# A change to a kernel

A Trainium2 kernel in raw Bass. Each change is traced through the code before it is run; then its result is given, and at the end why.

## The inputs

From the reference program:

~~~python
kernel_name = 'mk_metaformer_d2_conv_nchw768_r4_e2e7c2'
~~~

The reference program's inputs, by name, type and shape:

~~~text
x: float32 [16, 192, 16, 16]
L0_conv_Wg: float32 [16, 192, 192]
L0_conv_bg: float32 [16, 192]
L0_ffn_gate_w: float32 [192, 8]
L0_ffn_w_up: float32 [8, 192, 768]
L0_ffn_b_up: float32 [8, 768]
L0_ffn_w_down: float32 [8, 768, 192]
L0_ffn_b_down: float32 [8, 192]
L1_conv_Wq: float32 [192, 192]
L1_conv_Wk: float32 [192, 192]
L1_conv_Wv: float32 [192, 192]
L1_conv_Wb: float32 [192, 12]
L1_conv_Wo: float32 [192, 192]
L1_ffn_Wg: float32 [192, 8]
L1_ffn_W1: float32 [8, 192, 768]
L1_ffn_b1: float32 [8, 768]
L1_ffn_W2: float32 [8, 768, 192]
L1_ffn_b2: float32 [8, 192]
~~~

## The kernel

This version passes the check below. Parts that the changes do not touch are left out, as marked.

~~~python
from contextlib import ExitStack
import concourse.bass as bass
from concourse import mybir
F32 = mybir.dt.float32
I32 = mybir.dt.int32
U32 = mybir.dt.uint32
ALU = mybir.AluOpType
ACT = mybir.ActivationFunctionType
AX_X = mybir.AxisListType.X
P = 128
def spread(ap, axis, n):
    wide = ap.unsqueeze(axis)
    shape = list(wide.shape)
    shape[axis] = n
    return wide.broadcast_to(shape)
def repeat(eng, trips, body):
    body(0)
# ... lines 18 to 23 stand in the diff
    return not isinstance(i, int)
class Order:
    def __init__(self, eng, sem):
        self.eng, self.sem, self.base, self.k, self.it, self.per = eng, sem, 0, 0, 0, 0
    def mark(self, ins):
        ins.then_inc(self.sem, 1)
        self.k += 1
        return ins
    def wait(self):
        self.eng.wait_ge(self.sem, self.it * self.per + (self.base + self.k))
    def trip(self, i, per):
        self.it, self.per, self.k = i, per, 0
    def end_trip(self):
        assert self.k == self.per, f"the body leaves {self.k} marks"
    def leave(self, trips):
        self.base, self.k, self.it, self.per = self.base + self.per * trips, 0, 0, 0
def metaformer(nc, x, conv_w, conv_b, moe_args, delta_args, out, stages=9):
    B, C, H, W = x.shape
    L = H * W
    T = B * L
    NT = T // P
    CK = C // 2
    NG = conv_w.shape[0]
    GS = 4
    E = moe_args[0][0].shape[1]
    FF = moe_args[0][1].shape[2]
    FK = FF // P
    FH = FF // 2
    SLOT_TILES = 2 * NT + E
# ... lines 53 to 55 left out
    with ExitStack() as top:
        def sb(name, shape, dt=F32, ctx=top):
            return ctx.enter_context(nc.sbuf_tensor(name, shape, dt))
        def ps(name, shape, dt=F32, ctx=top):
            return ctx.enter_context(nc.psum_tensor(name, shape, dt))
        def sem(name):
            return top.enter_context(nc.semaphore(name))
# ... lines 63 to 66 left out
        res = sb("res", [P, NT, C])
        ident = sb("ident", [P, P])
        ones = sb("ones", [P, P])
        before = sb("before", [P, P])
# ... lines 71 to 74 left out
        lane_no = sb("lane_no", [P, 1])
        eps = {e: sb(f"eps{n}", [P, 1]) for n, e in enumerate((1e-5, 1e-6))}
        mu_var = sb("mu_var", [P, NT, 2])
        rstd = sb("rstd", [P, NT])
        bn = sb("bn", [P, GS, 6])
        aggr = sb("aggr", [P, GS, 2])
        fence = sb("fence", [P, 1])
        const_pool = sem("const_pool")
        with ExitStack() as c, nc.Block() as block:
            iota_i = sb("iota_i", [P, P], I32, c)
            @block.gpsimd
            def _(pool):
# ... lines 87 to 95 left out
                order.mark(pool.affine_select(out=ident[:], in_=ident[:], compare_op=ALU.not_equal, fill=1.0,
                                              base=0, pattern=[[-1, P]], channel_multiplier=1))
                order.mark(pool.affine_select(out=before[:], in_=before[:], compare_op=ALU.is_gt, fill=0.0,
                                              base=0, pattern=[[1, P]], channel_multiplier=-1))
                for dst, n, step, mult in ((expert_no, E, 1, 0), (tile_no, LISTED, 1, 0), (lane_no, 1, 0, 1)):
                    order.mark(pool.iota(iota_i[:, 0:n], pattern=[[step, n]], base=0, channel_multiplier=mult))
# ... lines 102 to 137 stand in the diff
            best = sb(nm("best"), [P, NT, 1], ctx=ctx)
            pick = sb(nm("pick"), [P, NT, 2, E], ctx=ctx)
            rank = sb(nm("rank"), [P, NT, 2], ctx=ctx)
            prob = sb(nm("prob"), [P, NT, 2], ctx=ctx)
# ... lines 142 to 149 stand in the diff
                idx = sb(nm("idx"), [P, Q, 8], U32, ctx=rc)
                idf = sb(nm("idf"), [P, Q, 2], ctx=rc)
                taken = sb(nm("taken"), [P, Q, E], ctx=rc)
                carry = sb(nm("carry"), [P, Q + 1, E], ctx=rc)
# ... lines 154 to 160 stand in the diff
                tilesi = sb(nm("tilesi"), [P, E], I32, ctx=rc)
                tiles = sb(nm("tiles"), [P, E], ctx=rc)
                upto = sb(nm("upto"), [P, E], ctx=rc)
                base = sb(nm("base"), [P, E], ctx=rc)
                wide = sb(nm("wide"), [P, NT * 2, E], ctx=rc)
                past = sb(nm("past"), [P, LISTED, E], ctx=rc)
                skipped = sb(nm("skipped"), [P, LISTED, E], ctx=rc)
                lf = sb(nm("lf"), [P, 4, LISTED], ctx=rc)
# ... lines 169 to 182 stand in the diff
                        sp.dma_start(gate[:], gate_w.rearrange("(k c) e -> c k e", k=2)).then_inc(gate_in, 16)
# ... lines 184 to 216 stand in the diff
                        act.activation(ex[:], ex[:], ACT.Exp).then_inc(exp_done, 1)
# ... lines 218 to 225 stand in the diff
                                        pool.indirect_dma_start(
                                            expert_rows, bass.IndirectOffsetOnAxis(row[:, u, q, k:k + 1], 0),
                                            xn[:, u, q, :], None).then_inc(scattered[u], 16)
                        repeat(pool, TRIPS, body)
                        pool.wait_ge(pad_ready, 1)
# ... lines 231 to 258 stand in the diff
                                    order.mark(v.max(top8[:, q, :], lg[:, q, :]))
                                order.wait()
                                order.mark(v.tensor_copy(best[:, group, :], top8[:, :, 0:1]))
                                for q in range(Q):
                                    order.mark(v.max_index(idx[:, q, :], top8[:, q, :], lg[:, q, :]))
                                order.wait()
                                order.mark(v.tensor_copy(idf[:], idx[:, :, 0:2]))
                                order.wait()
                                chosen = pick[:, group, :, :]
                                order.mark(v.tensor_tensor(
# ... lines 269 to 275 stand in the diff
                                order.wait()
                                for q in range(Q):
                                    ins = v.tensor_tensor(carry[:, q + 1, :], carry[:, q, :], taken[:, q, :], ALU.add)
                                    ins.then_inc(carried, 1)
                                    v.wait_ge(carried, g * Q + (q + 1))
                                v.nop().then_inc(carry_ready, 1)
# ... lines 282 to 285 left out
                                order.wait()
                                order.mark(v.tensor_reduce(rank[:, group, :], mine[:], AX_X, ALU.add))
                                order.wait()
                                order.mark(v.scalar_tensor_tensor(rowf[:], idf[:], float(REGION), rank[:, group, :],
                                                                  ALU.mult, ALU.add))
                                order.wait()
# ... lines 292 to 298 stand in the diff
                            order.wait()
                        v.tensor_tensor(ex[:], logits[:], best[:].broadcast_to([P, NT, E]),
                                        ALU.subtract).then_inc(exp_in, 1)
# ... lines 302 to 328 left out
                        v.wait_ge(exp_done, 1)
                        step(v.tensor_reduce(den[:], ex[:], AX_X, ALU.add))
                        step(v.reciprocal(den[:], den[:]))
# ... lines 332 to 337 stand in the diff
                h = sb(nm("h"), [P, 2, FF], ctx=tc)
                hT = sb(nm("hT"), [P, 2, FK, P], ctx=tc)
# ... lines 340 to 349 left out
                TRIPS = SLOT_TILES // 2
                rows_of_tiles = expert_rows.rearrange("(t p) c -> t p c", p=P)
                out_tiles = slot_out.rearrange("(t p) c -> t p c", p=P)
                with nc.Block() as block:
                    @block.sync
                    def _(sp):
                        def load(tile, u):
                            r = sp.value_load(listed[0:1, 1, bass.ds(tile, 1)], min_val=0, max_val=E * REGION // P - 1)
                            sp.dma_start(xt[:, u, :], rows_of_tiles[bass.ds(r, 1), :, :].rearrange("t p c -> (t p) c")).then_inc(x_in[u], 16)
                        for u in range(2):
                            load(u, u)
                        def body(i):
                            for u in range(2):
                                sp.wait_ge(xT_psum, i * 2 + (u + 1))
                                load(i * 2 + (u + 2), u)
# ... lines 365 to 368 left out
                    def _(pe):
# ... lines 370 to 421 left out
                        def body(i):
                            for u in range(2):
                                turn(i * 2 + (u + 1), 1 - u)
                                hidden(i * 2 + (u + 1), 1 - u)
                        repeat(act, TRIPS, body)
                    @block.vector
                    def _(v):
# ... lines 429 to 443 left out
                    def _(pool):
                        def body(i):
                            for u in range(2):
                                pool.wait_ge(y_ready, i * 2 + (u + 1))
                                pool.dma_start(out_tiles[bass.ds(i * 2 + u, 1), :, :].rearrange("t p c -> (t p) c"), y[:, u, :]).then_inc(y_out[u], 16)
                        repeat(pool, TRIPS, body)
                        for u in range(2):
# ... lines 451 to 479 stand in the diff
                                v.scalar_tensor_tensor(one(res, i * 4 + u), got[:, u, 0, :], prob[:, at, 0], one(res, i * 4 + u),
                                                       ALU.mult, ALU.add).then_inc(half_added, 1)
# ... lines 482 to 488 stand in the diff
            D = C // NH
            K = 16
            HB = P // (L // K)
            HALVES = B // HB
            HT = NT // HALVES
# ... lines 494 to 500 stand in the diff
            area1 = sb("area1", [P, 2 * K * P * 2 // 2], ctx=ctx)
            tT = area1[0:CK, :].rearrange("c (k t) -> c k t", k=2)
# ... lines 503 to 509 left out
            wqT = sb("wqT", [CK, 2, P, X], ctx=ctx)
            AREA3 = max(4 * 8 * CK + 8 * C, 4 * HB * X + 8 * C + 4 * C + 16 * CK)
            area3 = sb("area3", [P, AREA3], ctx=ctx)
            k_blk = area3[0:CK, 0:4 * 8 * CK].rearrange("c (u k p m) -> c u k p m", u=2, k=2, p=8)
            kq_out = area3[:, 4 * 8 * CK:4 * 8 * CK + 8 * C].rearrange("p (u g c) -> p u g c", u=2, g=4)
            at = 0
# ... lines 516 to 530 left out
            bank = ps("bank", [P, 8, 512], ctx=ctx)
            kq_rows = dram("kq_rows", [HALVES, P // 4, P, C])
# ... lines 533 to 539 stand in the diff
            S = {s: sem(s) for s in names}
            yk_in = [sem(f"yk_in{u}") for u in range(2)]
            uo_out = [sem(f"uo_out{u}") for u in range(2)]
            kk_out = [sem(f"kk_out{u}_") for u in range(2)]
            heads_of = lambda ap: ap.rearrange("p (h d) -> p h d", d=D)
            heads = lambda ap: ap.rearrange("p t (h d) -> p t h d", d=D)
            with nc.Block() as block:
                @block.gpsimd
                def _(pool):
# ... lines 549 to 554 left out
                    pool.affine_select(out=blocks[:], in_=blocks[:], compare_op=ALU.is_ge, fill=0.0, base=D - 1,
                                       pattern=[[D, HC], [0, D]], channel_multiplier=-1).then_inc(S["d_blocks"], 1)
                    pool.wait_ge(S["d_blocks"], 1)
                    with pool.Fori(0, HALVES) as hb:
                        for c in range(16):
                            u = c % 2
# ... lines 561 to 566 stand in the diff
                @block.sync
                def _(sp):
# ... lines 569 to 575 left out
                    with sp.Fori(0, HALVES) as hb:
# ... lines 577 to 599 left out
                        def load(n, u):
                            for j in range(4):
                                sp.dma_start(yk[32 * j:32 * j + 32, u, :, :],
                                             chunk_in[j, bass.ds(n, 1), :, :, :].rearrange("o x b c -> (o x) b c")).then_inc(yk_in[u], 16)
# ... lines 604 to 626 left out
                def _(pe):
                    pe.wait_ge(S["d_weights"], 16 * 5)
                    with pe.Fori(0, HALVES) as hb:
# ... lines 630 to 649 left out
                        for t in range(K):
                            if t < 2:
                                pe.wait_ge(S["beta_copied"], hb * K + K)
                            else:
                                pe.wait_ge(S["kq_copied"], hb * K + (t - 1))
                            for x in range(2):
                                for k in range(2):
                                    lo = (1 - x) * C + k * CK
                                    last = pe.transpose(bank[0:CK, 6 + t % 2, (2 * x + k) * P:(2 * x + k + 1) * P], qkv[:, t, lo:lo + CK], ident[:])
# ... lines 659 to 665 stand in the diff
                                pe.wait_ge(S["kk_copied"], hb * 8 + (c // 2 - 1))
                            for g in range(2):
                                for j in range(4):
# ... lines 669 to 721 left out
                def _(act):
                    with act.Fori(0, HALVES) as hb:
# ... lines 724 to 752 left out
                        with act.Fori(0, NCH // 2) as i:
                            for u in range(2):
                                act.wait_ge(S["half_open"], hb + 1)
                                act.wait_ge(S["wq_free"], hb * (NCH + 2) + (i * 2 + (u + 1)))
                                act.activation(wq_n[:, u, :, :, :], wqT[:].rearrange("c k (b n) x -> c k b n x", n=NCH)[:, :, :, bass.ds(i * 2 + u, 1), :].rearrange("c k b o x -> c k b (o x)"),
                                               ACT.Copy).then_inc(S["wq_ready"], 1)
# ... lines 759 to 770 stand in the diff
                        v.wait_ge(S["half_open"], hb + 1)
                        for g in range(4):
# ... lines 773 to 793 left out
                        v.tensor_tensor(heads(qkv[:, :, 0:2 * C]), heads(qkv[:, :, 0:2 * C]), spread(ss[:], 3, D), ALU.mult).then_inc(S["norms"], 1)
                        v.wait_ge(S["gates"], hb + 1)
                        v.wait_ge(S["norms"], hb * 2 + 2)
                        order.mark(v.tensor_tensor(heads(z[:, :, 0, :]), heads(qkv[:, :, 2 * C:3 * C]), spread(beta[:], 3, D), ALU.mult))
                        order.mark(v.tensor_tensor(heads(z[:, :, 1, :]), heads(qkv[:, :, C:2 * C]), spread(beta[:], 3, D), ALU.mult))
                        for c in range(16):
                            u = c % 2
                            v.wait_ge(S["kq_copied"], hb * K + K)
# ... lines 802 to 810 stand in the diff
                            for f in range(2):
                                pr = tmp[:, 0:C * i].rearrange("p (h x j) -> p h x j", h=NH, x=D)
# ... lines 813 to 826 left out
                        def chunks(i):
                            for u in range(2):
# ... lines 829 to 831 left out
                                for s in range(2):
                                    at = slice(64 * s, 64 * s + 64)
# ... lines 834 to 853 left out
                        v.nop().then_inc(S["o_ready"], 1)
                        for j in range(HT):
                            v.wait_ge(S["y_psum_d"], hb * HT + (j + 1))
# ... lines 857 to 864 stand in the diff
                eng.dma_start(w1[0:CK, k, :, :], up[:, k * CK:(k + 1) * CK, :].rearrange("e c f -> c e f")).then_inc(done, 16)
            eng.dma_start(w1[CK:CK + 1, 0, :, :], b_up.rearrange("(o e) f -> o e f", o=1)).then_inc(done, 16)
            for k in range(FK):
                eng.dma_start(w2[:, k, :, :], down[:, k * P:(k + 1) * P, :].rearrange("e p d -> p e d")).then_inc(done, 16)
            eng.dma_start(b2[:].rearrange("p e c -> p (e c)"), b_down.rearrange("e d -> (e d)").partition_broadcast(P)).then_inc(done, 16)
        LOADS = 16 * (2 + 1 + FK + 1)
        with ExitStack() as m0:
            w1 = sb("w1_0", [CK + 1, 2, E, FF], ctx=m0)
            w2 = sb("w2_0", [P, FK, E, C], ctx=m0)
            b2 = sb("b2_0", [P, E, C], ctx=m0)
            w_in = sem("w_in0")
            with ExitStack() as a:
                xc = sb("xc", [CK, 2, T], ctx=a)
                xn = sb("xn", [CK, 2, T], ctx=a)
                BLK = 512
                NB = T // BLK
                GRP = 4
# ... lines 882 to 885 left out
                bias = sb("bias", [CK, 2, NG], ctx=a)
# ... lines 887 to 891 left out
                with ExitStack() as s1:
                    ps_mean = ps("ps_mean", [CK, GRP, BLK], ctx=s1)
                    ps_var = ps("ps_var", [CK, GRP, BLK], ctx=s1)
                    with nc.Block() as block:
                        @block.sync
                        def _(sp):
                            for b in range(0, B, 4):
                                for k in range(2):
                                    sp.dma_start(xc[:, k, b * L:(b + 4) * L].rearrange("c (b l) -> c b l", b=4),
                                                 x[b:b + 4, k * CK:(k + 1) * CK, :, :].rearrange("b c h w -> c b (h w)")).then_inc(x_in, 16)
                            with nc.allow_non_contiguous_dma("a small bias"):
                                for k in range(2):
                                    sp.dma_start(bias[:, k, :], conv_b[:, k * CK:(k + 1) * CK].rearrange("g c -> c g")).then_inc(bias_in, 16)
# ... lines 905 to 950 left out
                with ExitStack() as s2:
# ... lines 952 to 956 left out
                    with nc.Block() as block:
                        @block.sync
                        def _(sp):
                            def body(i):
                                for j in range(GS):
                                    u = j % 2
                                    if later(i) or j >= 2:
                                        sp.wait_ge(wT_psum, i * GS + (j - 1))
                                    sp.dma_start(w_raw[:, u, :, :], conv_w[bass.ds(i * GS + j, 1), :, :].rearrange("o (k p) c -> p (o k) c", k=2)).then_inc(w_raw_in[u], 16)
                            repeat(sp, GS, body)
# ... lines 967 to 992 left out
                        def _(act):
                            def body(i):
                                for j in range(GS):
                                    act.wait_ge(wT_psum, i * GS + (j + 1))
                                    if later(i) or j >= 2:
                                        act.wait_ge(conv_psum, i * GS + (j - 1))
                                    act.activation(w_T[:, j % 2, :, :], ps_w[:, j % 2, 0:2 * C].rearrange("c (k o) -> c k o", k=2), ACT.Copy).then_inc(wT_ready, 1)
                            repeat(act, GS, body)
                        @block.vector
                        def _(v):
                            v.wait_ge(bias_in, 32)
                            def body(i):
                                for j in range(GS):
                                    v.wait_ge(conv_psum, i * GS + (j + 1))
                                    for o in range(2):
                                        v.scalar_tensor_tensor(
                                            places(xc, o, i, j), ps_c[:, j % 2, o * B * 16:(o + 1) * B * 16].rearrange("c (r w) -> c r w", w=W // GS),
                                            bias[:, o, bass.ds(i * GS + j, 1)], places(xc, o, i, j), ALU.add, ALU.add).then_inc(conv_done, 1)
                            repeat(v, GS, body)
                with ExitStack() as s3:
                    ps_t = ps("ps_t", [P, 4, 512], ctx=s3)
                    turned, copied = sem("turned"), sem("copied")
                    with nc.Block() as block:
# ... lines 1016 to 1033 stand in the diff
        if stages >= 4:
            with ExitStack() as m1:
                w1 = sb("w1_1", [CK + 1, 2, E, FF], ctx=m1)
# ... lines 1037 to 1077 stand in the diff
_OUTS = [((16, 192, 16, 16), 'float32')]
def kernel(**inputs):
    import numpy as _np
# ... lines 1081 to 1096 left out
~~~

## The check

Each version is built for the chip and then run in the instruction-level simulator with its race detector on. The run must end, and the outputs must be finite and agree with the reference within bounds. A version can fail by a data race, a semaphore race, a deadlock, NaN or inf, wrong values, a read of memory that it has not written, or a refusal by the build. The simulator fills memory that was never written with NaN and refuses most reads of bytes that still belong to an earlier tile.

## Change 1, to the kernel above

~~~diff
--- before.py
+++ after.py
@@ -18,6 +18,13 @@
     if trips > 1:
         with eng.Fori(1, trips) as i:
             body(i)
+def repeat_to_last(eng, trips, body):
+    body(0, True, trips == 1)
+    if trips > 2:
+        with eng.Fori(1, trips - 1) as i:
+            body(i, False, False)
+    if trips > 1:
+        body(trips - 1, False, True)
 def one(t, i):
     return t[:, bass.ds(i, 1), :].rearrange("p o c -> p (o c)")
 def later(i):
@@ -102,36 +109,38 @@
                     order.wait()
                     order.mark(pool.tensor_copy(dst[:], iota_i[:, 0:n]))
                     order.wait()
-        def token_stats(tag, e):
-            stats_dve, std_ready = sem(f"stats_dve{tag}"), sem(f"std_ready{tag}")
-            with nc.Block() as block:
-                @block.vector
-                def _(v):
-                    order = Order(v, stats_dve)
-                    def body(i):
-                        order.trip(i, 2 * GS + 1)
-                        if later(i):
-                            order.wait()
-                        for u in range(GS):
-                            order.mark(v.bn_stats(bn[:, u, :], one(res, i * GS + u)))
-                        order.wait()
-                        v.tensor_copy(fence[:], lane_no[:])
-                        for u in range(GS):
-                            order.mark(v.bn_aggr(aggr[:, u, :], bn[:, u, :]))
-                        order.wait()
-                        order.mark(v.tensor_copy(mu_var[:, bass.ds(i * GS, GS), :], aggr[:]))
-                        order.end_trip()
-                    repeat(v, NT // GS, body)
-                    order.leave(NT // GS)
-                    v.wait_ge(std_ready, 1)
-                    v.reciprocal(rstd[:], rstd[:])
-                @block.scalar
-                def _(act):
-                    act.wait_ge(stats_dve, (2 * GS + 1) * (NT // GS))
-                    act.activation(rstd[:], mu_var[:, :, 1], ACT.Sqrt, bias=eps[e][:, 0:1]).then_inc(std_ready, 1)
-        def moe(n, act_fn, w1, w2, b2, w_sem, w_full, ctx):
+        STATS_MARKS = 2 * GS + 1
+        dve = sem("dve")
+        stats_ready, std_ready = sem("stats_ready"), sem("std_ready")
+        dve_marked = [0]
+        deviations = [0, 0]
+        def dve_order(v):
+            order = Order(v, dve)
+            order.base = dve_marked[0]
+            return order
+        def dve_leaves(order):
+            dve_marked[0] = order.base + order.k
+        def group_stats(v, order, i):
+            for u in range(GS):
+                order.mark(v.bn_stats(bn[:, u, :], one(res, i * GS + u)))
+            order.wait()
+            v.tensor_copy(fence[:], lane_no[:])
+            for u in range(GS):
+                order.mark(v.bn_aggr(aggr[:, u, :], bn[:, u, :]))
+            order.wait()
+            order.mark(v.tensor_copy(mu_var[:, bass.ds(i * GS, GS), :], aggr[:]))
+        def deviations_act(act, e):
+            deviations[0] += 1
+            act.wait_ge(stats_ready, deviations[0])
+            act.activation(rstd[:], mu_var[:, :, 1], ACT.Sqrt, bias=eps[e][:, 0:1]).then_inc(std_ready, 1)
+        def deviations_dve(v, order):
+            deviations[1] += 1
+            order.wait()
+            v.nop().then_inc(stats_ready, 1)
+            v.wait_ge(std_ready, deviations[1])
+            v.reciprocal(rstd[:], rstd[:])
+        def moe(n, act_fn, w1, w2, b2, w_sem, w_full, ctx, load, next_eps):
             gate_w = moe_args[n][0]
-            token_stats(f"_m{n}", 1e-5)
             nm = lambda s: f"{s}{n}"
             gate = sb(nm("gate"), [CK, 2, E], ctx=ctx)
             logits = sb(nm("logits"), [P, NT, E], ctx=ctx)
@@ -142,8 +151,9 @@
             slot = sb(nm("slot"), [P, NT, 2], U32, ctx=ctx)
             listed = sb(nm("listed"), [P, 2, LISTED], U32, ctx=ctx)
             Q = 4
+            RING = 4
             with ExitStack() as rc:
-                xn = sb(nm("xn"), [P, 2, Q, C], ctx=rc)
+                xn = sb(nm("xn"), [P, RING, Q, C], ctx=rc)
                 xnT = sb(nm("xnT"), [CK, 2, Q, P], ctx=rc)
                 lg = sb(nm("lg"), [P, Q, E], ctx=rc)
                 top8 = sb(nm("top8"), [P, Q, 8], ctx=rc)
@@ -154,7 +164,7 @@
                 place = sb(nm("place"), [P, Q, E], ctx=rc)
                 mine = sb(nm("mine"), [P, Q, 2, E], ctx=rc)
                 rowf = sb(nm("rowf"), [P, Q, 2], ctx=rc)
-                row = sb(nm("row"), [P, 2, Q, 2], U32, ctx=rc)
+                row = sb(nm("row"), [P, RING, Q, 2], U32, ctx=rc)
                 total = sb(nm("total"), [P, E], ctx=rc)
                 padf = sb(nm("padf"), [P, E], ctx=rc)
                 pad = sb(nm("pad"), [P, E], U32, ctx=rc)
@@ -169,14 +179,14 @@
                 ex = sb(nm("ex"), [P, NT, E], ctx=rc)
                 den = sb(nm("den"), [P, NT], ctx=rc)
                 psT = ps(nm("psT"), [CK, 2, Q, P], ctx=rc)
-                psL = ps(nm("psL"), [P, 512], ctx=rc)
+                psL = ps(nm("psL"), [P, 2, 512], ctx=rc)
                 psR = ps(nm("psR"), [P, 512], ctx=rc)
-                (gate_in, dve, xn_ready, xnT_psum, xnT_ready, logits_psum, taken_ready, rank_psum, row_ready,
+                (gate_in, xn_ready, xnT_psum, xnT_ready, logits_psum, taken_ready, rank_psum, row_ready,
                  carry_ready, total_psum, pad_ready, padded, exp_in, exp_done) = [sem(nm(s)) for s in (
-                    "gate_in", "dve", "xn_ready", "xnT_psum", "xnT_ready", "logits_psum", "taken_ready", "rank_psum",
+                    "gate_in", "xn_ready", "xnT_psum", "xnT_ready", "logits_psum", "taken_ready", "rank_psum",
                     "row_ready", "carry_ready", "total_psum", "pad_ready", "padded", "exp_in", "exp_done")]
-                scattered = [sem(nm(f"scattered{u}_")) for u in range(2)]
-                TRIPS = NT // (2 * Q)
+                scattered = [sem(nm(f"scattered{u}_")) for u in range(RING)]
+                TRIPS = NT // (RING * Q)
                 with nc.Block() as block:
                     @block.sync
                     def _(sp):
@@ -184,33 +194,39 @@
                     @block.tensor
                     def _(pe):
                         pe.wait_ge(gate_in, 16)
-                        def body(i):
-                            for u in range(2):
-                                g = i * 2 + u
-                                pe.wait_ge(xn_ready, g * Q + Q)
-                                for q in range(Q):
-                                    for k in range(2):
-                                        last = pe.transpose(psT[:, k, q, :], xn[:, u, q, k * CK:(k + 1) * CK], ident[:])
-                                last.then_inc(xnT_psum, 1)
-                                pe.wait_ge(xnT_ready, g + 1)
-                                for q in range(Q):
-                                    for k in range(2):
-                                        last = pe.matmul(psL[:, q * E:(q + 1) * E], xnT[:, k, q, :], gate[:, k, :],
-                                                         start=k == 0, stop=k == 1)
-                                last.then_inc(logits_psum, 1)
-                                pe.wait_ge(carry_ready, g + 1)
+                        def score(g, u):
+                            pe.wait_ge(xn_ready, g * Q + Q)
+                            for q in range(Q):
+                                for k in range(2):
+                                    last = pe.transpose(psT[:, k, q, :], xn[:, u, q, k * CK:(k + 1) * CK], ident[:])
+                            last.then_inc(xnT_psum, 1)
+                            pe.wait_ge(xnT_ready, g + 1)
+                            for q in range(Q):
+                                for k in range(2):
+                                    last = pe.matmul(psL[:, u % 2, q * E:(q + 1) * E], xnT[:, k, q, :], gate[:, k, :],
+                                                     start=k == 0, stop=k == 1)
+                            last.then_inc(logits_psum, 1)
+                        def body(i, first, last):
+                            for u in range(RING):
+                                g = i * RING + u
+                                if not (last and u == RING - 1):
+                                    score(i * RING + (u + 1), (u + 1) % RING)
+                                pe.wait_ge(carry_ready, i * RING + (u + 1))
                                 pe.matmul(psR[:, 0:Q * E], before[:], taken[:].rearrange("p q e -> p (q e)"),
                                           start=True, stop=False)
                                 pe.matmul(psR[:, 0:Q * E], ones[:], carry[:, 0:Q, :].rearrange("p q e -> p (q e)"),
                                           start=False, stop=True).then_inc(rank_psum, 1)
-                        repeat(pe, TRIPS, body)
-                        pe.wait_ge(row_ready, 2 * TRIPS)
+                        score(0, 0)
+                        repeat_to_last(pe, TRIPS, body)
+                        pe.wait_ge(row_ready, RING * TRIPS)
                         pe.matmul(psR[:, 0:E], ones[:], carry[:, Q, :], start=True, stop=True).then_inc(total_psum, 1)
                     @block.scalar
                     def _(act):
+                        if load:
+                            load(act)
                         def body(i):
-                            for u in range(2):
-                                act.wait_ge(xnT_psum, i * 2 + (u + 1))
+                            for u in range(RING):
+                                act.wait_ge(xnT_psum, i * RING + (u + 1))
                                 act.activation(xnT[:], psT[:], ACT.Copy).then_inc(xnT_ready, 1)
                         repeat(act, TRIPS, body)
                         act.wait_ge(exp_in, 1)
@@ -218,8 +234,8 @@
                     @block.gpsimd
                     def _(pool):
                         def body(i):
-                            for u in range(2):
-                                pool.wait_ge(row_ready, i * 2 + (u + 1))
+                            for u in range(RING):
+                                pool.wait_ge(row_ready, i * RING + (u + 1))
                                 pool.nop(nofuse=True)
                                 for q in range(Q):
                                     for k in range(2):
@@ -231,28 +247,33 @@
                         for e in range(E):
                             pool.indirect_dma_start(expert_rows, bass.IndirectOffsetOnAxis(pad[:, e:e + 1], 0),
                                                     zeros[:], None).then_inc(padded, 16)
-                        for u in range(2):
+                        for u in range(RING):
                             pool.wait_ge(scattered[u], TRIPS * Q * 2 * 16)
                         pool.wait_ge(padded, E * 16)
                     @block.vector
                     def _(v):
-                        order = Order(v, dve)
+                        order = dve_order(v)
                         order.mark(v.memset(carry[:], 0.0))
+                        order.base += 1
                         order.leave(0)
-                        order.base = 1
-                        def body(i):
-                            order.trip(i, 2 * (2 * Q + 11))
-                            for u in range(2):
-                                g = i * 2 + u
-                                if later(i):
-                                    v.wait_ge(scattered[u], i * (Q * 2 * 16))
-                                for q in range(Q):
-                                    at = bass.ds(g * Q + q, 1)
-                                    v.tensor_scalar(xn[:, u, q, :], one(res, g * Q + q), mu_var[:, at, 0], rstd[:, at],
-                                                    ALU.subtract, ALU.mult).then_inc(xn_ready, 1)
+                        def normalise(i, u, first):
+                            at_ring, trip = u % RING, i + u // RING
+                            if u == RING or not first:
+                                v.wait_ge(scattered[at_ring], trip * (Q * 2 * 16))
+                            for q in range(Q):
+                                tile = i * (RING * Q) + (u * Q + q)
+                                at = bass.ds(tile, 1)
+                                v.tensor_scalar(xn[:, at_ring, q, :], one(res, tile), mu_var[:, at, 0], rstd[:, at],
+                                                ALU.subtract, ALU.mult).then_inc(xn_ready, 1)
+                        def body(i, first, last):
+                            order.trip(i, RING * (2 * Q + 11))
+                            for u in range(RING):
+                                g = i * RING + u
+                                if not (last and u == RING - 1):
+                                    normalise(i, u + 1, first)
                                 group = bass.ds(g * Q, Q)
                                 v.wait_ge(logits_psum, g + 1)
-                                order.mark(v.tensor_copy(lg[:], psL[:, 0:Q * E].rearrange("p (q e) -> p q e", q=Q)))
+                                order.mark(v.tensor_copy(lg[:], psL[:, u % 2, 0:Q * E].rearrange("p (q e) -> p q e", q=Q)))
                                 order.wait()
                                 order.mark(v.tensor_copy(logits[:, group, :], lg[:]))
                                 for q in range(Q):
@@ -269,7 +290,7 @@
                                     chosen.rearrange("p q k e -> p (q k) e"), spread(expert_no[:], 1, 2 * Q),
                                     spread(idf[:].rearrange("p q k -> p (q k)"), 2, E), ALU.is_equal))
                                 order.wait()
-                                if later(i) or u:
+                                if not first or u:
                                     v.wait_ge(rank_psum, g)
                                 order.mark(v.tensor_tensor(taken[:], pick[:, group, 0, :], pick[:, group, 1, :], ALU.add))
                                 order.mark(v.tensor_copy(carry[:, 0, :], carry[:, Q, :]))
@@ -292,7 +313,8 @@
                                 v.tensor_copy(row[:, u, :, :], rowf[:]).then_inc(row_ready, 1)
                             order.end_trip()
                         carried = sem(nm("carried"))
-                        repeat(v, TRIPS, body)
+                        normalise(0, 0, True)
+                        repeat_to_last(v, TRIPS, body)
                         order.leave(TRIPS)
                         def step(ins):
                             order.mark(ins)
@@ -332,6 +354,7 @@
                         step(v.tensor_tensor(wide[:].rearrange("p (t k) e -> p t k e", k=2), pick[:], spread(ex[:], 2, 2), ALU.mult))
                         step(v.tensor_reduce(prob[:].rearrange("p t k -> p (t k)"), wide[:], AX_X, ALU.add))
                         step(v.tensor_tensor(prob[:], prob[:], spread(den[:], 2, 2), ALU.mult))
+                        dve_leaves(order)
             with ExitStack() as tc:
                 xt = sb(nm("xt"), [P, 2, C], ctx=tc)
                 xT = sb(nm("xT"), [CK + 1, 2, 2, P], ctx=tc)
@@ -451,29 +474,33 @@
                             pool.wait_ge(y_out[u], 16 * TRIPS)
             with ExitStack() as gc:
                 got = sb(nm("got"), [P, 4, 2, C], ctx=gc)
+                at_idx = sb(nm("at_idx"), [P, 4, 2], U32, ctx=gc)
                 gathered = [sem(nm(f"gathered{u}_")) for u in range(4)]
-                half_added, added = sem(nm("half_added")), sem(nm("added"))
+                half_added, added, idx_set = [sem(nm(s)) for s in ("half_added", "added", "idx_set")]
+                oc = sb(nm("oc"), [CK, 2, 2, L], ctx=gc)
+                ps_o = ps(nm("ps_o"), [CK, 2, 2, L], ctx=gc)
+                if not next_eps:
+                    o_turned, o_copied = sem("o_turned"), sem("o_copied")
+                    o_out = [sem(f"o_out{u}") for u in range(2)]
                 TRIPS = NT // 4
                 with nc.Block() as block:
                     @block.gpsimd
                     def _(pool):
                         def body(i):
                             for u in range(4):
-                                if later(i):
-                                    pool.wait_ge(added, i * 4 + (u - 3))
-                                for k in range(2):
-                                    pool.tensor_copy(at_idx[:, u, k:k + 1], slot[:, bass.ds(i * 4 + u, 1), k]).then_inc(idx_set, 1)
-                                pool.wait_ge(idx_set, i * 8 + (2 * u + 2))
+                                pool.wait_ge(idx_set, i * 4 + (u + 1))
                                 pool.nop(nofuse=True)
                                 for k in range(2):
                                     pool.indirect_dma_start(got[:, u, k, :], None, slot_out,
                                                             bass.IndirectOffsetOnAxis(at_idx[:, u, k:k + 1], 0)).then_inc(gathered[u], 16)
-                        at_idx = sb(nm("at_idx"), [P, 4, 2], U32, ctx=gc)
-                        idx_set = sem(nm("idx_set"))
                         repeat(pool, TRIPS, body)
                     @block.vector
                     def _(v):
-                        def body(i):
+                        order = dve_order(v)
+                        for u in range(4):
+                            v.tensor_copy(at_idx[:, u, :], slot[:, u, :]).then_inc(idx_set, 1)
+                        def body(i, first, last):
+                            order.trip(i, STATS_MARKS if next_eps else 0)
                             for u in range(4):
                                 at = bass.ds(i * 4 + u, 1)
                                 v.wait_ge(gathered[u], i * 32 + 32)
@@ -482,7 +509,57 @@
                                 v.wait_ge(half_added, i * 4 + (u + 1))
                                 v.scalar_tensor_tensor(one(res, i * 4 + u), got[:, u, 1, :], prob[:, at, 1], one(res, i * 4 + u),
                                                        ALU.mult, ALU.add).then_inc(added, 1)
-                        repeat(v, TRIPS, body)
+                                if not last:
+                                    v.wait_ge(added, i * 4 + (u + 1))
+                                    v.tensor_copy(at_idx[:, u, :], one(slot, i * 4 + (u + 4))).then_inc(idx_set, 1)
+                            if next_eps:
+                                if not first:
+                                    order.wait()
+                                if last:
+                                    v.wait_ge(added, i * 4 + 4)
+                                group_stats(v, order, i)
+                        repeat_to_last(v, TRIPS, body)
+                        if next_eps:
+                            order.leave(TRIPS)
+                            deviations_dve(v, order)
+                            dve_leaves(order)
+                    if next_eps:
+                        @block.scalar
+                        def _(act):
+                            deviations_act(act, next_eps)
+                    else:
+                        @block.tensor
+                        def _(pe):
+                            for b in range(B):
+                                pe.wait_ge(added, 2 * b + 2)
+                                if b >= 2:
+                                    pe.wait_ge(o_copied, b - 1)
+                                for k in range(2):
+                                    for s in range(2):
+                                        last = pe.transpose(ps_o[:, b % 2, k, s * P:(s + 1) * P],
+                                                            res[:, 2 * b + s, k * CK:(k + 1) * CK], ident[:])
+                                last.then_inc(o_turned, 1)
+                        @block.scalar
+                        def _(act):
+                            def body(i):
+                                for b in range(2):
+                                    act.wait_ge(o_turned, i * 2 + (b + 1))
+                                    if later(i):
+                                        act.wait_ge(o_out[b], i * 32)
+                                    act.activation(oc[:, b, :, :], ps_o[:, b, :, :], ACT.Copy).then_inc(o_copied, 1)
+                            repeat(act, TRIPS, body)
+                        @block.sync
+                        def _(sp):
+                            def body(i):
+                                for b in range(2):
+                                    sp.wait_ge(o_copied, i * 2 + (b + 1))
+                                    sp.nop(nofuse=True)
+                                    for k in range(2):
+                                        sp.dma_start(out[bass.ds(i * 2 + b, 1), k * CK:(k + 1) * CK, :, :].rearrange("b c h w -> (b c) (h w)"),
+                                                     oc[:, b, k, :]).then_inc(o_out[b], 16)
+                            repeat(sp, TRIPS, body)
+                            for b in range(2):
+                                sp.wait_ge(o_out[b], 32 * TRIPS)
         def delta(ctx):
             wq, wk, wv, wb, wo = delta_args
             NH = wb.shape[1]
@@ -494,7 +571,6 @@
             HC = NH // 2
             X = K + K
             NCH = L // K
-            token_stats("_d", 1e-6)
             w_all = sb("w_all", [CK, 2, 3 * C + NH], ctx=ctx)
             w_o = sb("w_o", [CK, 2, C], ctx=ctx)
             blocks = sb("blocks", [CK, HC, D], ctx=ctx)
@@ -533,7 +609,7 @@
             yk_rows = dram("yk_rows", [HALVES * P, X, 2 * C])
             uo_rows = dram("uo_rows", [HALVES * P, X, C])
             names = ("d_weights", "d_blocks", "d_pool", "half_open", "t_ready", "t_turned", "t_copied", "proj_psum",
-                     "proj_act", "beta_copied", "squares", "norms", "gates", "d_dve", "kq_turned", "kq_copied", "kblk_dve",
+                     "proj_act", "beta_copied", "squares", "norms", "gates", "kq_turned", "kq_copied", "kblk_dve",
                      "kblk_pool", "kk_psum", "kk_copied", "kp_in", "k_out", "z_ready", "w_turned", "w_copied",
                      "y_copied", "y_out", "s_zero", "s_ready", "wq_ready", "ws_psum", "uo_ready", "s_psum", "uo_in",
                      "o_ready", "o_turned_d", "o_copied_d", "y_psum_d", "y_added", "z_rows", "t_added", "wq_free")
@@ -561,6 +637,9 @@
                             pool.wait_ge(S["kq_copied"], hb * K + K)
                             if c >= 2:
                                 pool.wait_ge(S["kk_psum"], hb * 16 + (c - 1))
+                            if c % 3 == 2:
+                                pool.nop().then_inc(S["kblk_pool"], 1)
+                                continue
                             pool.tensor_tensor(k_blk[:, u, 0, :, :].rearrange("c p (h t) -> c p h t", h=HC),
                                                spread(wqT[:, 0, 8 * c:8 * c + 8, 0:K], 2, HC), spread(blocks[:], 1, 8),
                                                ALU.mult).then_inc(S["kblk_pool"], 1)
@@ -659,7 +738,7 @@
                             last.then_inc(S["kq_turned"], 1)
                         for c in range(16):
                             u = c % 2
-                            pe.wait_ge(S["kblk_dve"], hb * 16 + (c + 1))
+                            pe.wait_ge(S["kblk_dve"], hb * (16 + 5) + (c + 1 + (c + 1) // 3))
                             pe.wait_ge(S["kblk_pool"], hb * 16 + (c + 1))
                             v4 = (c // 2) % 2
                             if c >= 4:
@@ -759,12 +838,13 @@
                         for t in range(K):
                             act.wait_ge(S["o_turned_d"], hb * K + (t + 1))
                             act.activation(oT[:, :, t::K], bank[0:CK, 6 + t % 2, 0:2 * P].rearrange("c (k p) -> c k p", k=2), ACT.Copy).then_inc(S["o_copied_d"], 1)
+                    deviations_act(act, 1e-5)
                 @block.vector
                 def _(v):
-                    order = Order(v, S["d_dve"])
+                    order = dve_order(v)
                     v.nop().then_inc(S["half_open"], 1)
                     with v.Fori(0, HALVES) as hb:
-                        order.trip(hb, 16 + 1 + 2 + 1 + 15 * 5 + 2 + 16 * 5)
+                        order.trip(hb, 16 + 1 + 2 + 1 + 15 * 5 + 2 + 16 * 5 + (HT // GS) * STATS_MARKS)
                         def step(ins):
                             order.mark(ins)
                             order.wait()
@@ -802,9 +882,11 @@
                             v.wait_ge(S["d_blocks"], 1)
                             if c >= 2:
                                 v.wait_ge(S["kk_psum"], hb * 16 + (c - 1))
-                            v.tensor_tensor(k_blk[:, u, 1, :, :].rearrange("c p (h t) -> c p h t", h=HC),
-                                            spread(wqT[:, 1, 8 * c:8 * c + 8, 0:K], 2, HC), spread(blocks[:], 1, 8),
-                                            ALU.mult).then_inc(S["kblk_dve"], 1)
+                            mine = (0, 1) if c % 3 == 2 else (1,)
+                            for k in mine:
+                                v.tensor_tensor(k_blk[:, u, k, :, :].rearrange("c p (h t) -> c p h t", h=HC),
+                                                spread(wqT[:, k, 8 * c:8 * c + 8, 0:K], 2, HC), spread(blocks[:], 1, 8),
+                                                ALU.mult).then_inc(S["kblk_dve"], 1)
                         v.wait_ge(S["kp_in"], hb * 16 + 16)
                         step(v.tensor_tensor(kp[:, 0:K, :, :], kp[:, 0:K, :, :], spread(beta[:], 3, K), ALU.mult))
                         for i in range(1, K):
@@ -857,8 +939,16 @@
                             tile = hb * HT + j
                             v.tensor_tensor(one(res, tile), one(res, tile), bank[:, 4 + j % 2, 0:C], ALU.add).then_inc(S["y_added"], 1)
                         v.wait_ge(S["y_added"], hb * HT + HT)
+                        for g in range(HT // GS):
+                            if g:
+                                order.wait()
+                            group_stats(v, order, hb * (HT // GS) + g)
+                        order.wait()
                         v.nop().then_inc(S["half_open"], 1)
                         order.end_trip()
+                    order.leave(HALVES)
+                    deviations_dve(v, order)
+                    dve_leaves(order)
         def load_experts(eng, n, w1, w2, b2, done):
             _, up, b_up, down, b_down = moe_args[n]
             for k in range(2):
@@ -1016,18 +1106,34 @@
                         @block.tensor
                         def _(pe):
                             for t in range(NT):
-                                if t >= 4:
+                                if t >= GS:
                                     pe.wait_ge(copied, t - 3)
                                 for k in range(2):
                                     last = pe.transpose(ps_t[:, t % 4, k * CK:(k + 1) * CK], xc[:, k, t * P:(t + 1) * P], ident[0:CK, 0:CK])
                                 last.then_inc(turned, 1)
                         @block.vector
                         def _(v):
-                            for t in range(NT):
-                                v.wait_ge(turned, t + 1)
-                                v.tensor_copy(res[:, t, :], ps_t[:, t % 4, 0:C]).then_inc(copied, 1)
+                            order = dve_order(v)
+                            def body(i):
+                                order.trip(i, STATS_MARKS)
+                                v.wait_ge(copied, i * GS + GS)
+                                if later(i):
+                                    order.wait()
+                                group_stats(v, order, i)
+                            repeat(v, NT // GS, body)
+                            order.leave(NT // GS)
+                            deviations_dve(v, order)
+                            dve_leaves(order)
+                        @block.scalar
+                        def _(act):
+                            def body(i):
+                                for u in range(GS):
+                                    act.wait_ge(turned, i * GS + (u + 1))
+                                    act.activation(one(res, i * GS + u), ps_t[:, u, 0:C], ACT.Copy).then_inc(copied, 1)
+                            repeat(act, NT // GS, body)
+                            deviations_act(act, 1e-5)
             if stages >= 2:
-                moe(0, ACT.Gelu, w1, w2, b2, w_in, LOADS, m0)
+                moe(0, ACT.Gelu, w1, w2, b2, w_in, LOADS, m0, None, 1e-6)
         if stages >= 3:
             with ExitStack() as d:
                 delta(d)
@@ -1037,41 +1143,7 @@
                 w2 = sb("w2_1", [P, FK, E, C], ctx=m1)
                 b2 = sb("b2_1", [P, E, C], ctx=m1)
                 w_in = sem("w_in1")
-                with nc.Block() as block:
-                    @block.scalar
-                    def _(act):
-                        load_experts(act, 1, w1, w2, b2, w_in)
-                moe(1, ACT.Relu, w1, w2, b2, w_in, LOADS, m1)
-        with ExitStack() as o:
-            oc = sb("oc", [CK, 2, 2, L], ctx=o)
-            ps_o = ps("ps_o", [CK, 2, 2, L], ctx=o)
-            o_turned, o_copied = sem("o_turned"), sem("o_copied")
-            o_out = [sem(f"o_out{u}") for u in range(2)]
-            with nc.Block() as block:
-                @block.tensor
-                def _(pe):
-                    for b in range(B):
-                        if b >= 2:
-                            pe.wait_ge(o_copied, b - 1)
-                        for k in range(2):
-                            for s in range(2):
-                                last = pe.transpose(ps_o[:, b % 2, k, s * P:(s + 1) * P], res[:, 2 * b + s, k * CK:(k + 1) * CK], ident[:])
-                        last.then_inc(o_turned, 1)
-                @block.vector
-                def _(v):
-                    for b in range(B):
-                        v.wait_ge(o_turned, b + 1)
-                        if b >= 2:
-                            v.wait_ge(o_out[b % 2], 32 * (b // 2))
-                        v.tensor_copy(oc[:, b % 2, :, :], ps_o[:, b % 2, :, :]).then_inc(o_copied, 1)
-                @block.sync
-                def _(sp):
-                    for b in range(B):
-                        sp.wait_ge(o_copied, b + 1)
-                        for k in range(2):
-                            sp.dma_start(out[b, k * CK:(k + 1) * CK, :, :].rearrange("c h w -> c (h w)"), oc[:, b % 2, k, :]).then_inc(o_out[b % 2], 16)
-                    for u in range(2):
-                        sp.wait_ge(o_out[u], 32 * (B // 2))
+                moe(1, ACT.Relu, w1, w2, b2, w_in, LOADS, m1, lambda eng: load_experts(eng, 1, w1, w2, b2, w_in), None)
 _INS = ['x', 'L0_conv_Wg', 'L0_conv_bg', 'L0_ffn_gate_w', 'L0_ffn_w_up', 'L0_ffn_b_up', 'L0_ffn_w_down', 'L0_ffn_b_down',
         'L1_conv_Wq', 'L1_conv_Wk', 'L1_conv_Wv', 'L1_conv_Wb', 'L1_conv_Wo', 'L1_ffn_Wg', 'L1_ffn_W1', 'L1_ffn_b1',
         'L1_ffn_W2', 'L1_ffn_b2']
~~~

### Trace

1. The hunks in order.
 - `repeat_to_last`: first and last trips peeled.
 - Stats: `token_stats` gives way to `group_stats`, `deviations_act` and `deviations_dve`, one shared `dve` semaphore with `dve_marked`, plus `stats_ready` and `std_ready`.
 - Router: `xn` and `row` get 4 slots, `psL` 2 banks, `scattered` 4 semaphores; PE scores and DVE normalises one group ahead; `load(act)` moves into the router block.
 - Gather: DVE fills `at_idx` and counts `idx_set`; stats or output transposes (`oc`, `ps_o`, `o_*`) join the block.
 - Delta: Pool skips `k_blk` half 0 when `c % 3 == 2` and issues a `nop`; DVE does that half; the PE count changes; stats are added per half.
 - s3: ACT copies to `res`, DVE makes stats. The final output block is removed.

2. Sizes. `_OUTS` gives B=16, C=192, L=256, so T=4096, NT=32, CK=96. Router TRIPS = 32/16 = 2; gather TRIPS = 8. With 2, `repeat_to_last` runs body(0,True,False) and body(1,False,True). With 8 it runs 0, then 1..6, then 7. No trip is lost or doubled.

3. Does the shared `dve` count stay right? `dve_order` sets `base` to the marks so far. In the router, the memset mark makes k=1, `order.base += 1` records it, and `leave(0)` clears k. `group_stats` has 4+4+1 = 9 marks = `STATS_MARKS`. `dve_leaves` stores base plus k in each block whose marks matter later; the last gather has no marks. The counts agree.

4. Router ring on DVE. normalise(0,0) takes no wait. In trip 0, u=0..2 fill slots 1..3 freely; u=3 calls normalise(0,4,True), slot 0, tiles 16..19, waiting `scattered[0]` >= 128, which is 4*2 DMAs of 16. Group 0's `row_ready` was already issued, so Pool can supply it. In trip 1, slots 1..3 wait for 128 each; u=3 is last and skips. `row[:, u]` is rewritten only after the same `scattered[u]` wait. Both rings are safe.

5. Router PE. score(0,0), then score(1,1) needs `xn_ready` >= 8, which DVE supplies before its wait on `logits_psum` 1, so there is no cycle. `psL[:, u % 2]` for group 2 reuses bank 0 after PE has waited `carry_ready` >= 1, and DVE marked and waited out the `lg` copy before that. `xnT` for group g+1 is written after `xnT_psum`, behind group g's matmuls on PE, whose matmuls finish in program order. `psT` takes 2 banks, `psL` 2, `psR` 1, fewer than 8.

6. Gather. DVE primes `at_idx` with four `idx_set` increments. Pool waits i*4+u+1. DVE rewrites `at_idx[:, u]` after `gathered[u]` >= i*32+32 and after `added` >= i*4+u+1, so both the index reads and the reads of `got` are over; the next gather follows that increment. The largest slot index is 6*4+7 = 31. Before the stats, `added` is awaited for all four tiles, on the last trip by `v.wait_ge(added, i * 4 + 4)`.

7. Output in the last gather. PE waits `added` >= 2b+2, so tiles 2b and 2b+1 are final; for b=15 that is 32. Bank reuse waits `o_copied` >= b-1. ACT waits `o_out[b]` >= i*32, matching two DMAs of 16 per use. SP writes 96 rows of 256. The waits of the removed block all have a counterpart.

8. s3. ACT writes `res` after `turned`; PE reuses a bank after `copied` >= t-3; DVE starts stats at `copied` >= i*4+4. `deviations_dve` waits out every mark before its `nop` signals `stats_ready`, so that sequencer increment is sound.

9. Delta stats. HB=8, HALVES=2, HT=16, so four groups add 36 marks, as `(HT // GS) * STATS_MARKS` says. `order.wait()` precedes the `half_open` nop. The groups cover only the half just finished, and `rstd` is replaced after the loop.

10. Delta `k_blk`, the DVE count. c = 2, 5, 8, 11, 14 give two increments. PE at c=0,1,2 waits for 1, 2, 4; at c=5 for 8; at c=15 for 21 = 16+5. These match. The slot reuse at c=4, when Pool overwrites what DVE wrote at c=2, waits `kk_psum` >= 3, after PE read it.

11. Delta `k_blk`, the Pool count. PE waits `kblk_pool` >= hb*16+(c+1). Can a different increment supply it? In the first half:
 - c=0: `pool.tensor_tensor` into slot 0, count +1 on completion.
 - c=1: `pool.tensor_tensor` into slot 1, +1 on completion.
 - c=2: `pool.wait_ge(S["kk_psum"], 1)`, then `pool.nop().then_inc(S["kblk_pool"], 1)`.
 The Trainium skill's PSUM page states that a nop is a sequencer instruction: it waits only for earlier instructions to be dispatched, and its increment is no completion signal.

12. Does the `kk_psum` wait close this? `kk_psum` >= 1 says PE finished c=0, which required Pool's c=0 alone. Nothing in it names c=1. So c=0's increment makes 1, PE runs c=0, the Pool sequencer passes its wait, and the nop can make 2 while c=1's multiply still runs. PE for c=1 waits for exactly 2 from Pool, and the DVE wait of 2 covers only half 1 of the slot. PE may then read `k_blk[:, 1, 0]` half written. The Pool multiply handles 8*128 = 1024 elements per partition, so it is not short against the c=0 matmuls.

13. The other places repeat the pattern: at c=5 the nop waits for `kk_psum` >= 4 (c=3 done) while Pool's c=4 may be in flight; PE at c=4 waits for 5, which the nop's increment can supply. No printed line waits for Pool's previous multiply before the nop; the other nops that signal in the diff follow a wait for completion.

14. `load(act)` issues the second expert weights after delta's blocks have ended, and `w_in` is handed to moe as before. The SBUF total cannot be formed, since several tiles are left out; `xn` grows by 6 KiB and `oc` is 4 KiB.

15. Weighing: the ring, gather, stats and output changes close. The open fault is `kblk_pool`, where a wait for 2 can be met by the nop's increment instead of the multiply's. The forecast is a semaphore race on that count, with the data race on `k_blk` as its consequence. The remaining doubt is whether the checker treats a Pool nop as ordered behind the multiply in front of it.

Verdict before the run: it fails with a semaphore race (chance of passing: 27 in 100).

### Result

The version failed with a semaphore race.

~~~text
SemaphoreRace: PE (I-3777) waits for semaphore $177 kblk_pool >= 2, which can be met by Pool (I-3027) (incremented it to 2) and also by Pool (I-3032) (incremented it to 3): on hardware the wait may pass after either.
~~~

## Trying a fix

Steps 11 to 13 found this fault: PE (I-3777) is the c=1 wait on kblk_pool for 2. By the count, Pool (I-3027) is c=1's `tensor_tensor` and Pool (I-3032) the c=2 nop, which can land first. The nop needs Pool's earlier multiplies finished.

~~~diff
--- before.py
+++ after.py
@@ -639,4 +639,5 @@
                                 pool.wait_ge(S["kk_psum"], hb * 16 + (c - 1))
                             if c % 3 == 2:
+                                pool.wait_ge(S["kblk_pool"], hb * 16 + c)
                                 pool.nop().then_inc(S["kblk_pool"], 1)
                                 continue
~~~

Before chunk c, Pool has issued exactly `hb * 16 + c` increments of `kblk_pool`, so the new wait is met by its own earlier work and cannot deadlock. At c = 2, 5, 8, 11 and 14 the nop now follows every increment PE counted. PE's counts and the split with DVE stay as they are. The remaining risk is a second fault that this race hid, in the left-out lines, the space total or the output block. Chance of passing: 80 in 100.

The patched version passed the check.

The run confirms that the patched version passes the check; it was not run on a chip. The patch cures the fault and keeps the split of `k_blk` between Pool and DVE. Pool's c=3 already waits `kk_psum` >= 2, which needs PE's c=1 and so Pool's c=1 multiply; the added wait therefore asks for nothing that this next multiply does not already wait for, and the same holds at c = 5, 8, 11 and 14. PE's count of `kblk_pool` is another place to mend.

## Why change 1 failed

The deciding rule comes from the Trainium skill's PSUM page: a nop runs on the sequencer, which waits for earlier instructions to be dispatched, not completed. Before the change every `kblk_pool` increment in this loop sat on a Pool multiply, so the count rose only as multiplies finished. The wait in front of the nop restores that meaning. By that page's rule the fault could also show on a chip: PE could read a half-written `k_blk` slot (not run).

The trace in hindsight. Steps 11 and 12 decided it. Two slips changed nothing. Step 12 gives "8*128 = 1024 elements"; `k_blk` has 4*8*CK columns over u=2, k=2, p=8, so m=96 and a multiply covers 8*96 = 768. Step 13 says the other signalling nops "follow a wait for completion"; the first `v.nop().then_inc(S["half_open"], 1)` directly follows `order = dve_order(v)`, with no wait in its block. Step 15's doubt, whether the checker orders a Pool nop behind the multiply, is settled: it does not. Step 14 formed no space total, which would have rested on left-out lines; the patched version passed with the ring and `oc` as the change sized them.

To carry over. When a change replaces a counted engine instruction by a nop that keeps the semaphore count, check, for each wait that counts earlier instructions but not the nop, that the nop's increment is ordered after those instructions' increments or after the wait itself. If it is ordered after neither, the nop's increment can stand in for one of theirs.
